# A change to a kernel

A Trainium2 kernel in raw Bass. Each change is traced through the code before it is run; then its result is given, and at the end why.

## The inputs

From the reference program:

~~~python
kernel_name = 'mk_seq_postln_d1_jaxref_r8_e10f01'
~~~

The reference program's inputs, by name, type and shape:

~~~text
L0_attn_x: float32 [8, 512, 128]
L0_attn_Wq: float32 [128, 128]
L0_attn_bq: float32 [128]
L0_attn_Wk: float32 [128, 128]
L0_attn_bk: float32 [128]
L0_attn_Wv: float32 [128, 128]
L0_attn_bv: float32 [128]
L0_attn_Wo: float32 [128, 128]
L0_attn_bo: float32 [128]
L0_attn_phase_modulators: float32 [16, 16]
L0_attn_interference_weights: float32 [16]
L0_ffn_index_b: int32 [256]
L0_ffn_index_t: int32 [256]
L0_ffn_sw1: float32 [64, 128]
L0_ffn_sb1: float32 [64]
L0_ffn_sw2: float32 [64, 128]
L0_ffn_sb2: float32 [64]
L0_ffn_sw3: float32 [128, 64]
L0_ffn_sb3: float32 [128]
L0_ffn_s_ln_g: float32 [64]
L0_ffn_s_ln_b: float32 [64]
L0_ffn_sg_w: float32 [1, 128]
L0_ffn_sg_b: float32 [1]
L0_ffn_eg_w: float32 [8, 128]
L0_ffn_eg_b: float32 [8]
L0_ffn_exp_bias: float32 [8]
L0_ffn_ew1: float32 [8, 64, 128]
L0_ffn_eb1: float32 [8, 64]
L0_ffn_ew2: float32 [8, 64, 128]
L0_ffn_eb2: float32 [8, 64]
L0_ffn_ew3: float32 [8, 128, 64]
L0_ffn_eb3: float32 [8, 128]
L0_ffn_sel_ln_g: float32 [64]
L0_ffn_sel_ln_b: float32 [64]
~~~

## The kernel

This version passes the check below. Parts that the changes do not touch are left out, as marked.

~~~python
from contextlib import ExitStack
import numpy as np
import concourse.bass as bass
from concourse import mybir
ALU = mybir.AluOpType
ACT = mybir.ActivationFunctionType
AX = mybir.AxisListType
F32 = mybir.dt.float32
F32R = mybir.dt.float32r
I32 = mybir.dt.int32
I16 = mybir.dt.int16
BF16 = mybir.dt.bfloat16
P = 128
B, S, E = 8, 512, 128
H, D = 16, 8
W = 16
HID = 64
EXPERTS = 8
M = 256
NB = 4
NG = B // NB
T = S // P
GT = NB * T
NT = B * T
UNITS = NG * H
L = 32
SCALE = float(1.0 / np.sqrt(D))
# ... lines 28 to 32 left out
SLOTS = 3
W_GROUPS = [(0, 3), (3, 3), (6, 3), (9, 3), (12, 3), (15, 1)]
WA = W - 1
X_COLS = NB * S
SHARED_B = 2
ACT_LAST = T * X_COLS - (NB - SHARED_B) * S
PIECES = T + 1
LOG2_E = float(np.log2(np.e))
# ... lines 41 to 55 left out
NWG = len(W_GROUPS)
GROUP_AT = [0, 1, 2, 3, 5, 4]
FIRST_OF = {w0: g for g, (w0, n) in enumerate(W_GROUPS)}
LAST_OF = {w0 + n - 1: g for g, (w0, n) in enumerate(W_GROUPS)}
# ... lines 60 to 67 left out
A = D + 1
VPAD = (SLOTS - 1) * A
LOOP_TILES, LOOP_CHUNKS = 2, GT // 2
# ... lines 71 to 80 left out
FF_EXP_STEP = 19
def postln_kernel(nc, a):
    with ExitStack() as ctx:
# ... lines 84 to 87 left out
        x_group = sb("x_group", [P, NB * S])
        comb = sb("comb", [P, NT, E])
        s_t = sb("s_t", [P, 2, T * NB * S])
        x_rows = s_t[:, 1, 0:NT * E].rearrange("p (j e) -> p j e", e=E)
        probs = sb("probs", [P, 2, T * NB * S])
        weighted = sb("weighted", [P, SLOTS, GT * D])
        summed = sb("summed", [P, SLOTS, GT * D])
        o_sb = sb("o_sb", [P, 2, S])
        q_t = sb("q_t", [P, S])
        k_t = sb("k_t", [P, S])
        v_t = sb("v_t", [P, S])
        m_pad = sb("m_pad", [P, T, P])
        v_pad = sb("v_pad", [P, 2, GT, A + 2 * VPAD])
        r_z = sb("r_z", [P, GT * SLOTS])
        x_y = sb("x_y", [P, X_COLS])
        x_p = sb("x_p", [P, X_COLS])
        x_next = x_p[:]
        x_2k = sb("x_2k", [P, X_COLS], BF16)
        x_n = x_2k[:].bitcast(I16)
        c2_last = sb("c2_last", [P, 2, H])
        ln_one = sb("ln_one", [P, 1])
        ident = sb("ident", [P, P])
        w_qkv = sb("w_qkv", [P, 3, E])
        b_qkv = sb("b_qkv", [P, 3, H])
        w_head = sb("w_head", [P, 2, 3, L])
        b_head = sb("b_head", [P, 2, 3])
        c2 = sb("c2", [P, W, H])
# ... lines 115 to 117 left out
        pm = probs[:, 1, 0:4 * W * H].rearrange("p (k n) -> p k n", k=4)
        w_o = sb("w_o", [P, E])
        sw12 = comb[:, NT - 1, :]
        sw12_t = sb("sw12_t", [P, 2 * HID])
        sw3 = comb[:, NT - 3:NT - 1, :].rearrange("p a (c h) -> p a c h", h=HID)
        sw3_t = sb("sw3_t", [P, 2, P])
# ... lines 124 to 142 left out
        loop_chunk = new_chunk(LOOP_TILES, from_loop_memory)
# ... lines 144 to 176 left out
        order = sb("order", [P, EXPERTS])
# ... lines 178 to 181 left out
        ones = bound[:, 0:P]
        w_sq = bound[:, P:3 * P]
        b_sq = bound[:, 3 * P:5 * P].rearrange("p (i e) -> p i e", i=2)
        by_head = bound[:, 5 * P:5 * P + 2 * H].rearrange("p (i h) -> p i h", i=2)
        w_sums = bound[:, 6 * P:8 * P]
        b_rows = bound[:, 8 * P:11 * P].rearrange("p (i e) -> p i e", i=3)
        b_own = bound[:, 11 * P:14 * P].rearrange("p (i e) -> p i e", i=3)
        row_dim = bound[:, 14 * P:14 * P + D]
        no_dim = bound[:, 15 * P:15 * P + 1]
        x_squares = probs[:, 0, 0:NT * E].rearrange("p (j e) -> p j e", e=E)
        wave = [probs[:, i // 4, (i % 4) * NB * S:(i % 4 + 1) * NB * S].rearrange("p (b k) -> p b k", b=NB) for i in range(8)]
        cos_small = x_y[:, P:P + 3 * NB].rearrange("p (i b) -> p i b", i=3)
        psum = ctx.enter_context(nc.psum_tensor("psum", [P, 8, S], F32))
        prep = psum[:, 0:4, :]
        o_ps = [psum[:, 4, :], psum[:, 5, :]]
        ot_ps = psum[:, 6, :].rearrange("p (j l) -> p j l", l=L)
# ... lines 198 to 206 stand in the diff
                 "qa_ready st_done st_copied exp_done pv_done o_copied ot_done rz_done norm_done sum_done comb_done chain "
                 "ffw_turned ffw_ready xr_loaded xb_ready cs_ready x1_ready x1_stored y2_ready out_stored "
                 "ff_pe1 ff_pe2 ff_pe3 ff_pe4 ff_pe6 ff_pe7 ff_dve1 ff_dve3 ff_dve4 ff_dve5 ff_dve6 ff_exp "
                 "x1b_ready stats_ready rstd_chain rstd_ready ln_ready x1_act tt_act piece_ready piece_used piece_chain u_act y2_act").split()
        s = {n: sem(n) for n in names}
        x_dram = a["L0_attn_x"].rearrange("b (t p) e -> p (b t) e", p=P)
        out_dram = a["out"].rearrange("b (t p) e -> p (b t) e", p=P)
        x1_dram = a["x1"].rearrange("(j p) e -> p j e", p=P)
        def on_all(ap, n):
            return ap.rearrange("(o n) -> o n", o=1).broadcast_to([P, n])
# ... lines 217 to 220 left out
        def one_way(eng):
            eng.wait_ge(s["flag_ready"], 1)
# ... lines 223 to 233 left out
        def cos_pe(pe):
            with pe.Fori(0, UNITS) as u:
                pe.wait_ge(s["c_staged"], u + 1)
                pe.wait_ge(s["c_free"], u + 1)
                pe.wait_ge(s["xg_loaded"], u // H * 16 + 16)
# ... lines 239 to 279 left out
        def cos_dve(dve):
            with dve.Fori(0, UNITS) as u:
# ... lines 282 to 284 left out
                nc.vector.tensor_scalar(k_t[:], prep[:, 1, :], b_head[:, 0, 1:2], None, ALU.add).then_inc(s["c_qkv"], 1)
                dve.wait_ge(s["c_vturned"], u + 1)
                nc.vector.tensor_copy(v_pad[:, 0, :, VPAD:VPAD + A].rearrange("p (b t) e -> p t b e", b=NB),
                                      prep[:, 3, :].rearrange("p (t b l) -> p t b l", t=T, b=NB)[:, :, :, 0:A]).then_inc(s["c_v"], 1)
                for qt in range(T):
# ... lines 290 to 293 left out
                    with dve.Fori(0, W) as w:
# ... lines 295 to 306 left out
                        nc.vector.tensor_scalar(wave[1], wave[1], float(np.pi), None, ALU.min).then_inc(s["c_angle"], 1)
                        dve.wait_ge(s["c_cos"], t1)
                        link(nc.vector.tensor_tensor(wave[2], wave[2], wave[0], ALU.mult))
                        nc.vector.tensor_reduce(cos_small[:, 0, :], wave[2], AX.X, ALU.max, negate=True).then_inc(s["c_max"], 1)
# ... lines 311 to 319 left out
                    nc.vector.tensor_copy(cos_small[:, 2, 0:1], cos_small[:, 1, 0:1]).then_inc(s["c_sum"], 1)
                    dve.wait_ge(s["c_turned"], n1)
                    nc.vector.tensor_copy(wave[5], psum[:, 4:8, :]).then_inc(s["c_copied"], 1)
                    dve.wait_ge(s["c_out"], n1)
                    g, h = u // H, u % H
                    nc.vector.tensor_copy(
                        comb[:, bass.ds(g * GT + qt, NB, T), bass.ds(h * D, D)],
                        prep[:, 0, 0:NB * D].rearrange("p (b d) -> p b d", d=D)).then_inc(s["c_tile"], 1)
                dve.wait_ge(s["c_tile"], u * T + T)
                nc.vector.tensor_copy(cos_small[:, 2, 0:1], cos_small[:, 1, 0:1]).then_inc(s["comb_done"], 1)
                nc.vector.tensor_copy(cos_small[:, 2, 1:2], cos_small[:, 1, 1:2]).then_inc(s["c_free"], 1)
# ... lines 331 to 339 stand in the diff
                    .then_inc(s["i_loaded"], 16)
            sp.wait_ge(s["sw3_zeroed"], 1)
            for dst, name in ((w_o[:], "L0_attn_Wo"), (sw12[0:HID, :], "L0_ffn_sw1"), (sw12[HID:P, :], "L0_ffn_sw2"),
                              (sw3[:, 0, 0, :], "L0_ffn_sw3"), (sw3[:, 1, 1, :], "L0_ffn_sw3")):
                sp.dma_start(dst, a[name]).then_inc(s["ffw_loaded"], 16)
            for i, at, name, n in ((BO, 0, "L0_attn_bo", E), (SB12, 0, "L0_ffn_sb1", HID), (SB12, HID, "L0_ffn_sb2", HID),
                                   (SB3, 0, "L0_ffn_sb3", E), (LN_S, 0, "L0_ffn_s_ln_g", HID), (LN_S, HID, "L0_ffn_s_ln_b", HID),
                                   (LN_X, 0, "L0_ffn_sel_ln_g", HID), (LN_X, HID, "L0_ffn_sel_ln_b", HID)):
                sp.dma_start(rows[:, i, at:at + n], on_all(a[name], n)).then_inc(s["ffw_loaded"], 16)
            sp.wait_ge(s["x_copied"], NT // 4)
            sp.dma_start(a["x_next"], x_next).then_inc(s["xn_stored"], 16)
            sp.wait_ge(s["xn_stored"], 16)
            fast = one_way(sp)
            with sp.If(fast == 1):
                sp.wait_ge(s["proj_done"], H)
                sp.dma_start(x_group[:], a["x_next"]).then_inc(s["xg_loaded"], 16)
            with sp.Else():
                sp.wait_ge(s["c_proj"], H)
                sp.dma_start(x_group[:], a["x_next"]).then_inc(s["xg_loaded"], 16)
            with sp.Fori(0, LOOP_CHUNKS) as k:
                tile = bass.ds(k * LOOP_TILES, LOOP_TILES)
                sp.dma_start(loop_chunk.xr, x_dram[:, tile, :]).then_inc(s["xr_loaded"], 16)
                sp.wait_ge(s["x1_ready"], k + 1)
                sp.dma_start(x1_dram[:, tile, :], loop_chunk.x1).then_inc(s["x1_stored"], 16)
                sp.wait_ge(s["y2_ready"], k + 2)
                sp.dma_start(out_dram[:, tile, :], loop_chunk.y).then_inc(s["out_stored"], 16)
            with sp.If(fast == 1):
                sp.wait_ge(s["proj_done"], UNITS)
                sp.dma_start(x_bo, x_dram[:, GT:NT, :]).then_inc(s["xr_loaded"], 16)
            with sp.Else():
                sp.wait_ge(s["c_proj"], UNITS)
                sp.dma_start(x_bo, x_dram[:, GT:NT, :]).then_inc(s["xr_loaded"], 16)
            sp.wait_ge(s["e_zeroed"], 1)
            for dst, src in ((ew[:, 0, :, :], a["L0_ffn_ew1"].rearrange("(c e) h d -> (e h) c d", c=EC)),
# ... lines 374 to 381 left out
                sp.dma_start(dst, src).then_inc(s["e_loaded"], 16)
            for ready, act_ready, dram, src, stored in (("x1_ready", "x1_act", x1_dram, rest.x1, "x1_stored"),
                                                        ("y2_ready", "y2_act", out_dram, rest.y, "out_stored")):
                n = HALF * TAIL_TILES
                sp.wait_ge(s[ready], LOOP_CHUNKS + HALF + (1 if ready == "y2_ready" else 0))
                sp.dma_start(dram[:, GT:GT + n, :], src[:, 0:n, :]).then_inc(s[stored], 16)
                sp.wait_ge(s[act_ready], TAIL_CHUNKS - HALF)
                sp.dma_start(dram[:, GT + n:NT, :], src[:, n:GT, :]).then_inc(s[stored], 16)
            sp.wait_ge(s["x1_stored"], ALL_STORED)
            sp.wait_ge(s["out_stored"], ALL_STORED)
        @block.gpsimd
        def _(pool):
            nc.gpsimd.memset(ident[:], 0.0).then_inc(s["masks_zeroed"], 1)
            nc.gpsimd.memset(minus_half[:], -0.5)
            nc.gpsimd.memset(quarter[:], 0.25)
            nc.gpsimd.memset(w_head[:], 0.0).then_inc(s["masks_zeroed"], 1)
            pool.wait_ge(s["masks_zeroed"], 2)
            nc.gpsimd.affine_select(out=ident[:], in_=ident[:], compare_op=ALU.not_equal, fill=1.0, base=0,
                                    pattern=[[-1, P]], channel_multiplier=1).then_inc(s["masks_ready"], 1)
            def stage(n, p, done=s["staged"]):
                h = n % H
                nc.gpsimd.tensor_copy(w_head[:, p, :, 0:D], w_qkv[:, :, bass.ds(h * D, D)])
                if done is s["c_staged"]:
                    nc.gpsimd.tensor_copy(c2_head[:, p, :], c2[:, :, bass.ds(h, 1)])
                nc.gpsimd.tensor_copy(b_head[:, p, :], b_qkv[:, :, bass.ds(h, 1)]).then_inc(done, 1)
            def rstd_pool(k, norm):
                ch, n, base = loop_chunk, k * NORMS + norm + 1, (k * NORMS + norm) * 4
                var, y, t = ch.var, ch.rstd, ch.nt
# ... lines 410 to 413 left out
                nc.gpsimd.tensor_tensor(var, sq_e, sq_o, ALU.add).then_inc(s["rstd_chain"], 1)
# ... lines 415 to 417 left out
                nc.gpsimd.tensor_scalar(var, var, 1.0 / (HID if norm == 1 else E), EPS, ALU.mult, ALU.add).then_inc(s["rstd_chain"], 1)
# ... lines 419 to 421 left out
                nc.gpsimd.tensor_tensor(var, var, t, ALU.add).then_inc(s["rstd_chain"], 1)
                pool.wait_ge(s["rstd_chain"], base + 4)
                nc.gpsimd.tensor_tensor(y, var, minus_half[:], ALU.pow).then_inc(s["rstd_ready"], 1)
            def add_rows(ch, k, loaded):
                pool.wait_ge(s["xr_loaded"], loaded)
                nc.gpsimd.tensor_tensor(ch.xb, ch.xr, rows[:, BO:BO + 1, :].broadcast_to([P, ch.k, E]), ALU.add) \
                    .then_inc(s["xb_ready"], 1)
            def add_sb3(ch, k, ready=None):
                pool.wait_ge(*(ready or (s["x1_ready"], k + 1)))
# ... lines 431 to 439 stand in the diff
            fast = one_way(pool)
            with pool.If(fast == 1):
                for g in range(NG):
                    if g == 1:
                        pool.wait_ge(s["ffw_loaded"], 16 * 13)
                    with pool.Fori(g * H // 2, (g + 1) * H // 2) as i:
                        for half in range(2):
                            pool.wait_ge(s["exp_done"], (i * 2 + half) * WA + 1)
                            stage(i * 2 + half + 1, 1 - half)
                            if g == 1 and half == 0:
                                k = i - H // 2
                                pool.wait_ge(s["comb_done"], H)
                                pool.wait_ge(s["y2_ready"], k + 1)
                                nc.gpsimd.tensor_copy(comb_chunk, comb[:, bass.ds(k * LOOP_TILES, LOOP_TILES), :]) \
                                    .then_inc(s["cs_ready"], 1)
                                add_rows(loop_chunk, k, k * 16 + 16)
                                rstd_pool(k, 0)
                                add_sb3(loop_chunk, k)
                            if g == 1 and half == 1:
                                rstd_pool(i - H // 2, 1)
# ... lines 460 to 466 stand in the diff
                pool.wait_ge(s["ffw_loaded"], 16 * 13)
                with pool.Fori(0, LOOP_CHUNKS) as k:
                    pool.wait_ge(s["c_free"], UNITS + 1)
                    pool.wait_ge(s["y2_ready"], k + 1)
                    nc.gpsimd.tensor_copy(comb_chunk, comb[:, bass.ds(k * LOOP_TILES, LOOP_TILES), :]) \
                        .then_inc(s["cs_ready"], 1)
                    add_rows(loop_chunk, k, k * 16 + 16)
# ... lines 474 to 478 left out
            nc.gpsimd.tensor_tensor(x_bo, x_bo, rows[:, BO:BO + 1, :].broadcast_to([P, GT, E]), ALU.add).then_inc(s["xb_ready"], 1)
            pool.wait_ge(s["i_ready"], 1)
            pool.wait_ge(s["x1_stored"], ALL_STORED)
# ... lines 482 to 487 left out
            pool.wait_ge(s["out_stored"], ALL_STORED)
            for j in range(MT):
                pool.indirect_dma_start(a["out"].rearrange("b t e -> (b t) e"), bass.IndirectOffsetOnAxis(index[:, 2, j:j + 1], 0),
                                        moe.y[:, j, :], None).then_inc(s["scattered"], 16)
            pool.wait_ge(s["scattered"], 16 * MT)
        @block.scalar
        def _(act):
            act.dma_start(pm[:, 0, :], on_all(a["L0_attn_phase_modulators"].rearrange("w h -> (w h)"), W * H)) \
                .then_inc(s["pm_loaded"], 16)
# ... lines 497 to 538 stand in the diff
                    exp_of_h(loop_chunk, k)
            def copy_tile(stage, c, done, n=TAIL_TILES):
                ch, k, t0 = chunk_of(c)
                act.wait_ge(s[f"ff_pe{stage}"], k + 1)
                nc.scalar.activation(ch.tt[:, 0:n, :].rearrange("p k e -> p (k e)"), tail_bank(stage, c)[:, 0:n * E], ACT.Copy) \
                    .then_inc(s[done], 1)
            def scale_tiles(src, dst, chunks, done):
                for c in chunks:
                    for j in range(c * TAIL_TILES, (c + 1) * TAIL_TILES):
                        last = nc.scalar.activation(dst[:, j, :], src[:, j, :], ACT.Identity, bias=tail.shift[:, j, :],
                                                    scale=tail.rstd[:, j, :])
# ... lines 550 to 555 left out
            nc.scalar.activation(gate_t, psum[:, 3, 0:G], ACT.Copy).then_inc(s["ew_ready"], 1)
# ... lines 557 to 563 left out
            nc.scalar.activation(gates, gates, ACT.Exp, scale=-1.0).then_inc(s["m_act"], 1)
            act.wait_ge(s["m_dve"], 3)
            nc.scalar.activation(moe.e, moe.h[:, :, 0:HID], ACT.Exp, scale=-1.0).then_inc(s["m_act"], 1)
            act.wait_ge(s["m_dve"], 4)
            nc.scalar.activation(pair, pair, ACT.Exp).then_inc(s["m_act"], 1)
# ... lines 569 to 574 left out
        def piece_dve(dve, n, op, u, p, h):
# ... lines 576 to 578 left out
            scale = c2_last[:, w - (WA - 1), h:h + 1]
            at, y, t = x_n[:, 0:cols], x_y[:, 0:cols], x_p[:, 0:cols]
            if op == 0:
                dve.wait_ge(s["piece_ready"], piece + 1)
                nc.vector.tensor_scalar(at, scores, scale, LOWEST_Y, ALU.mult, ALU.max).then_inc(s["piece_chain"], 1)
# ... lines 584 to 590 left out
            if op == 3:
                dve.wait_ge(s["piece_used"], piece + 1)
# ... lines 593 to 606 left out
        def piece_pe(pe, n, u):
            pe.wait_ge(s["piece_ready"], u * PIECES + (n + 2))
            if n == 0:
                pe.wait_ge(s["o_copied"], max(u * NWG + 1, 2))
            wg, kt = (NWG - 1, n) if n < T else (LAST_OF[WA - 1], T - 1)
            c0 = VPAD if n < T else VPAD - A * SLOT_OF[WA - 1]
            for b in range(NB) if n < T else range(SHARED_B, NB):
                at = b * S if n < T else (b - SHARED_B) * S
                last = nc.tensor.matmul(products_of(u, wg)[L * b:L * b + SLOTS * A, :],
# ... lines 616 to 638 stand in the diff
                for b in range(NB):
                    last = nc.tensor.matmul(banks(qt)[:, b, :], q_t[L * b:L * b + D, qt * P:(qt + 1) * P],
# ... lines 641 to 658 stand in the diff
                    last = nc.tensor.matmul(banks(kt)[:, b, :], k_t[L * b:L * b + R_AUG, kt * P:(kt + 1) * P],
                                            q_t[L * b:L * b + R_AUG, :], start=True, stop=True)
                last.then_inc(s["st_done"], 1)
# ... lines 662 to 668 stand in the diff
                nc.vector.tensor_scalar(k_t[:], prep[:, 1, :], b_head[:, p, 1:2], None, ALU.add).then_inc(s["qkv_ready"], 1)
            if 2 <= step < 2 + T:
                qt = step - 2
                dve.wait_ge(s["scores_done"], n * T + (qt + 1))
                nc.vector.tensor_reduce(m_pad[:, qt, :].rearrange("p (b l) -> p b l", l=L)[:, :, R_M:R_M + 1],
                                        banks(qt), AX.X, ALU.max, negate=True).then_inc(s["max_done"], 1)
            if step == 2 + T:
                dve.wait_ge(s["mrow_done"], n + 1)
                nc.vector.tensor_copy(v_pad[:, p, :, VPAD:VPAD + A].rearrange("p (b t) e -> p t b e", b=NB),
                                      prep[:, 1, :].rearrange("p (t b l) -> p t b l", t=T, b=NB)[:, :, :, 0:A])
                dve.wait_ge(s["qkv_ready"], n + 1)
# ... lines 680 to 690 stand in the diff
            if stage == 1:
                for j in range(ch.k):
                    last = nc.tensor.transpose(tile_of(bank, j), source[:, j, :], ident[:])
                last.then_inc(s["ff_pe1"], 1)
            if stage == 2:
                pe.wait_ge(s["ff_dve1"], k + 1)
                for j in range(ch.k):
                    last = nc.tensor.matmul(tile_of(bank, j), ch.tt[:, j, :], w_o[:], start=True, stop=True)
# ... lines 699 to 729 left out
        def rstd_of(link, ch, n):
            var, y, t = ch.var, ch.rstd, ch.nt
# ... lines 732 to 904 left out
        def tail_dve(dve):
# ... lines 906 to 961 left out
            done = tail.part(0, GT + MT)
            link(tile_stats(done, done.xb))
            rstd_of(link, done, E)
            shifts(done)
            for ch, k in chunks[:HALF]:
                scaled(ch, ch.xb, ch.y).then_inc(s["y2_ready"], 1)
            experts = tail.part(GT, MT)
# ... lines 969 to 998 stand in the diff
                    n1 = v * NWG + (at + 1)
                    pe.wait_ge(s["o_copied"], n1 + 2)
                    pe.wait_ge(s["norm_done"], n1)
                    for qt in range(T):
                        last = nc.tensor.transpose(psum[:, 6, qt * P:(qt + 1) * P],
                                                   o_sb[:, at % 2, qt * P:(qt + 1) * P], ident[:])
                    last.then_inc(s["ot_done"], 1)
                for u in range(UNITS):
                    g, p, k = u // H, u % 2, (u - H) // 2
                    def ff_step(m):
                        if g == 1 and m in FF_STEPS:
# ... lines 1010 to 1012 left out
                            if stage in (1, 6):
                                pe.wait_ge(s["st_copied"], min(u + 1, UNITS - 1) * T + T)
                            ff_pe(pe, stage, loop_chunk, k, ff_bank, comb_chunk)
                    for w in range(WA):
                        for v, n in due(u, w, PRODUCT_STEPS, LAST_PRODUCT_STEPS):
                            piece_pe(pe, n, v)
                        pe.wait_ge(s["exp_done"], u * WA + (w + 1))
                        if w in FIRST_OF:
                            wg = FIRST_OF[w]
                            pe.wait_ge(s["o_copied"], max(u * NWG + (wg + 1 if wg >= 2 else 2 * wg), 2))
# ... lines 1023 to 1031 left out
                        last.then_inc(s["pv_done"], 1)
# ... lines 1033 to 1048 left out
            pe.wait_ge(s["y2_ready"], LOOP_CHUNKS + 1)
# ... lines 1050 to 1059 left out
                    ch, k, t0 = chunk_of(c)
                    ready = {3: (s["x1_act"], c - HALF + 1), 4: (s["tt_act"], c - HALF + 1)}[stage] if stage in (3, 4) and c >= HALF else None
                    ff_pe(pe, stage, ch, k, tail_bank(stage, c), comb[:, t0:t0 + ch.k, :], ready)
            experts_down_pe(pe)
        @block.vector
        def _(dve):
            nc.vector.memset(half_pi[:], float(np.pi / 2))
            nc.vector.memset(ln_one[:], float(np.log(EXP2_ONE))).then_inc(s["piece_ready"], 1)
# ... lines 1068 to 1073 stand in the diff
            dve.wait_ge(s["c2_step"], 1)
            nc.vector.tensor_scalar(pm[:, 1, :], pm[:, 1, :], MAGIC, None, ALU.subtract).then_inc(s["c2_step"], 1)
            dve.wait_ge(s["c2_step"], 2)
            for i, part in enumerate(TWO_PI_PARTS):
                nc.vector.scalar_tensor_tensor(out=pm[:, 0, :], in0=pm[:, 1, :], scalar=-part, in1=pm[:, 0, :],
                                               op0=ALU.mult, op1=ALU.add).then_inc(s["c2_step"], 1)
# ... lines 1080 to 1097 stand in the diff
                                         b_rows.rearrange("p i (h d) -> p i h d", d=D), by_dim, ALU.mult))
# ... lines 1099 to 1110 stand in the diff
                dve.wait_ge(s["r_max"], 1)
                link(nc.vector.scalar_tensor_tensor(out=w_sums, in0=w_sums, scalar=x_sq[:, NT:NT + 1],
                                                    in1=b_sq.rearrange("p i e -> p (i e)"), op0=ALU.mult, op1=ALU.add))
                link(nc.vector.tensor_reduce(by_head, w_sums.rearrange("p (i h d) -> p i h d", i=2, d=D), AX.X, ALU.add))
                link(nc.vector.tensor_tensor(by_head[:, 0, :], by_head[:, 0, :], by_head[:, 1, :], ALU.mult))
                link(nc.vector.tensor_reduce(by_head[:, 1, 0:1], by_head[:, 0, :], AX.X, ALU.max))
# ... lines 1117 to 1154 stand in the diff
                def copy_products(v, at):
                    wg = GROUP_AT[at]
                    if wg == NWG - 1:
                        dve.wait_ge(s["piece_used"], v * PIECES + (T + 1))
                    else:
                        dve.wait_ge(s["pv_done"], v * WA + (sum(W_GROUPS[wg]) + 3))
                        if wg == LAST_OF[WA - 1]:
                            dve.wait_ge(s["piece_used"], v * PIECES + (PIECES + 1))
                    nc.vector.tensor_copy(o_sb[:, at % 2, :], products_of(v, wg)).then_inc(s["o_copied"], 1)
                def weigh(v, at):
# ... lines 1165 to 1169 left out
                    nc.vector.reciprocal(rz, ot[:, :, :, D]).then_inc(s["rz_done"], 1)
                    dve.wait_ge(s["rz_done"], n1 * 2 - 1)
                    nc.vector.tensor_tensor(rz, rz, iw[:, w0:w0 + n].rearrange("p (o r) -> p o r", o=1)
                                            .broadcast_to([P, GT, n]), ALU.mult).then_inc(s["rz_done"], 1)
                    dve.wait_ge(s["rz_done"], n1 * 2)
                    dst = (weighted if at else summed)[:, 0:n, :]
                    dve.wait_ge(s["sum_done"], v * NWG + max(at, 1))
                    nc.vector.tensor_tensor(
                        dst.rearrange("p r (j d) -> p j r d", d=D), ot[:, :, :, 0:D],
                        rz.rearrange("p j (r o) -> p j r o", o=1).broadcast_to([P, GT, n, D]),
                        ALU.mult).then_inc(s["norm_done"], 1)
                    if at:
                        dve.wait_ge(s["norm_done"], n1 + 1)
                        nc.vector.tensor_tensor(summed[:, 0:n, :], summed[:, 0:n, :], dst, ALU.add) \
                            .then_inc(s["sum_done"], 1)
                    if at == NWG - 1:
                        vg, h = v // H, v % H
                        dve.wait_ge(s["sum_done"], v * NWG + NWG)
                        nc.vector.tensor_tensor(weighted[:, 0, :], summed[:, 0, :], summed[:, 1, :], ALU.add) \
                            .then_inc(s["sum_done"], 1)
                        dve.wait_ge(s["sum_done"], v * NWG + (NWG + 1))
# ... lines 1191 to 1231 left out
def kernel(**inputs):
# ... lines 1233 to 1238 left out
    for name in _INS:
        x = _np.ascontiguousarray(inputs[name])
        arrays[f"in_{name}_dram"] = x
        args[name] = nc.dram_tensor(f"in_{name}_dram", x.shape, _mybir.dt.from_np(x.dtype), kind="ExternalInput").ap()
    args["x1"] = nc.dram_tensor("x1_dram", (4096, 128), _mybir.dt.float32, kind="Internal").ap()
    args["x_next"] = nc.dram_tensor("x_next_dram", (128, 2048), _mybir.dt.float32, kind="Internal").ap()
    args["out"] = nc.dram_tensor("out_0_dram", _OUT, _mybir.dt.float32, kind="ExternalOutput").ap()
# ... lines 1246 to 1248 left out
~~~

## The check

Each version is built for the chip and then run in the instruction-level simulator with its race detector on. The run must end, and the outputs must be finite and agree with the reference within bounds. A version can fail by a data race, a semaphore race, a deadlock, NaN or inf, wrong values, a read of memory that it has not written, or a refusal by the build. The simulator fills memory that was never written with NaN and refuses most reads of bytes that still belong to an earlier tile.

## Change 1, to the kernel above

~~~diff
--- before.py
+++ after.py
@@ -198,9 +198,9 @@
         ff_bank = psum[:, 3, :]
         def products_of(v, wg):
             return psum[:, 7, :] if wg == NWG - 1 else o_ps[(v * (NWG - 1) + wg) % 2]
-        names = ("x_loaded x2_loaded sw3_zeroed w_loaded ffw_loaded pm_loaded xg_loaded masks_zeroed b_loaded masks_ready xn_stored "
+        names = ("x_loaded_0 x_loaded_1 x_loaded_2 x_loaded_3 x2_loaded w_staged qk_projected w_summed_copied sw3_zeroed w_loaded ffw_loaded pm_loaded xg_loaded masks_zeroed b_loaded masks_ready xn_stored "
                  "i_loaded i_ready e_loaded e_zeroed ew_turned ew_ready gathered scattered m_pe m_dve m_act "
-                 "x_squared b_step st_shared  r_ready r_max ones_ready w_summed bound_chain flag_ready "
+                 "x_squared b_step r_ready r_max ones_ready w_summed bound_chain flag_ready "
                  "c_free c_staged c_proj c_qkv c_vturned c_v c_scores c_angle c_cos c_max c_exp c_sum c_turned "
                  "c_copied c_out c_tile c_chain "
                  "c2_step cos_done x_turned x_copied staged proj_done qkv_ready scores_done max_done mrow_done "
@@ -331,9 +331,8 @@
         block = ctx.enter_context(nc.Block())
         @block.sync
         def _(sp):
-            sp.dma_start(x_rows[:, 0:GT, :], x_dram[:, 0:GT, :]).then_inc(s["x_loaded"], 16)
-            for i, name in enumerate(("L0_attn_bq", "L0_attn_bk", "L0_attn_bv")):
-                sp.dma_start(b_rows[:, i, :], on_all(a[name], E)).then_inc(s["b_loaded"], 16)
+            for b in range(NB):
+                sp.dma_start(x_rows[:, b * T:(b + 1) * T, :], x_dram[:, b * T:(b + 1) * T, :]).then_inc(s[f"x_loaded_{b}"], 16)
             sp.dma_start(x_rows[:, GT:NT, :], x_dram[:, GT:NT, :]).then_inc(s["x2_loaded"], 16)
             for i, name in enumerate(("L0_ffn_index_b", "L0_ffn_index_t")):
                 sp.dma_start(index[:, i, :], a[name].rearrange("(j p) -> p j", p=P), allow_slow_non_contiguous=True) \
@@ -431,9 +430,9 @@
                 nc.gpsimd.tensor_tensor(ch.x1b, ch.x1, rows[:, SB3:SB3 + 1, :].broadcast_to([P, ch.k, E]), ALU.add) \
                     .then_inc(s["x1b_ready"], 1)
             pool.wait_ge(s["w_loaded"], 16 * 3)
+            nc.gpsimd.tensor_copy(w_head[:, 0, :, 0:D], w_qkv[:, :, 0:D]).then_inc(s["w_staged"], 1)
             pool.wait_ge(s["b_step"], B_LINKS)
-            pool.wait_ge(s["c2_step"], 7)
-            stage(0, 0)
+            nc.gpsimd.tensor_copy(b_head[:, 0, :], b_qkv[:, :, 0]).then_inc(s["staged"], 1)
             pool.wait_ge(s["r_ready"], 1)
             nc.gpsimd.partition_all_reduce(x_sq[:, NT:NT + 1], x_sq[:, NT:NT + 1], P, bass.bass_isa.ReduceOp.max) \
                 .then_inc(s["r_max"], 1)
@@ -460,7 +459,8 @@
                                 rstd_pool(i - H // 2, 2)
             with pool.Else():
                 pool.wait_ge(s["st_copied"], T)
-                pool.wait_ge(s["st_shared"], T // 2)
+                pool.wait_ge(s["c2_step"], 7)
+                pool.wait_ge(s["exp_done"], 1)
                 with pool.Fori(0, UNITS) as u:
                     pool.wait_ge(s["c_free"], u + 1)
                     stage(u, 0, s["c_staged"])
@@ -497,42 +497,56 @@
             act.dma_start(iw[:], on_all(a["L0_attn_interference_weights"], W)).then_inc(s["pm_loaded"], 16)
             for i, name in enumerate(("L0_attn_Wq", "L0_attn_Wk", "L0_attn_Wv")):
                 act.dma_start(w_qkv[:, i, :], a[name]).then_inc(s["w_loaded"], 16)
+            for i, name in enumerate(("L0_attn_bq", "L0_attn_bk", "L0_attn_bv")):
+                act.dma_start(b_rows[:, i, :], on_all(a[name], E)).then_inc(s["b_loaded"], 16)
             act.wait_ge(s["c2_step"], 6)
             nc.scalar.activation(pm[:, 3, :], pm[:, 2, :], ACT.Sin, bias=half_pi[:, 0:1], scale=-1.0).then_inc(s["cos_done"], 1)
             act.preload_act_table(ACT.Exp)
-            act.wait_ge(s["x_loaded"], 16)
-            act.wait_ge(s["x2_loaded"], 16)
             for j in range(NT):
+                if j < GT and j % T == 0:
+                    act.wait_ge(s[f"x_loaded_{j // T}"], 16)
+                if j == GT:
+                    act.wait_ge(s["x2_loaded"], 16)
                 last = nc.scalar.activation(x_squares[:, j, :], x_rows[:, j, :], ACT.Square, accum_out=x_sq[:, j:j + 1])
             last.then_inc(s["x_squared"], 1)
-            for kt in range(1, T, 2):
-                act.wait_ge(s["st_done"], kt + 1)
-                nc.scalar.activation(s_t[:, 0, kt * NB * S:(kt + 1) * NB * S], psum[:, 4:8, :].rearrange("p b q -> p (b q)"),
-                                     ACT.Copy).then_inc(s["st_shared"], 1)
-            act.wait_ge(s["st_shared"], T // 2)
+            for b in range(NB):
+                act.wait_ge(s["x_turned"], NB + b + 1)
+                nc.scalar.activation(x_next[:, b * S:(b + 1) * S], psum[:, 2 + b, :], ACT.Copy).then_inc(s["x_copied"], 1)
+            act.wait_ge(s["ffw_turned"], 1)
+            nc.scalar.activation(sw12_t[:], psum[:, 6, 0:P], ACT.Copy)
+            nc.scalar.activation(sw3_t[:].rearrange("p a n -> p (a n)"), psum[:, 6, P:3 * P], ACT.Copy).then_inc(s["ffw_ready"], 1)
+            act.wait_ge(s["c2_step"], 7)
+            scales = [act.alloc_register(f"scale{n}") for n in range(2)]
+            act.reg_load(scales[0], c2[0:1, 0, 0:1].bitcast(I32))
+            for kt in range(T):
+                act.wait_ge(s["st_copied"], kt + 1)
+                last = nc.scalar.activation(probs[:, 0, kt * X_COLS:(kt + 1) * X_COLS], s_t[:, 0, kt * X_COLS:(kt + 1) * X_COLS],
+                                            ACT.Exp, scale=scales[0])
+            last.then_inc(s["exp_done"], 1)
             def exp_of_h(ch, k):
                 act.wait_ge(s["ff_dve4"], k + 1)
                 nc.scalar.activation(ch.e, ch.h[:, :, 0:HID], ACT.Exp, scale=-1.0).then_inc(s["ff_exp"], 1)
             fast = one_way(act)
-            act.wait_ge(s["c2_step"], 7)
-            scales = [act.alloc_register(f"scale{n}") for n in range(2)]
             with act.If(fast == 1):
+                def exps(u, p, i, g, first=0):
+                    act.wait_ge(s["st_copied"], u * T + T)
+                    for w in range(first, WA):
+                        act.reg_load(scales[(p + w) % 2], c2[0:1, w, bass.ds(u - g * H, 1)].bitcast(I32))
+                        if g == 1 and p * WA + w == FF_EXP_STEP:
+                            exp_of_h(loop_chunk, i - H // 2)
+                        act.wait_ge(s["pv_done"], u * WA + (w + 2))
+                        if w == WA - 1:
+                            nc.scalar.activation(probs[:, (p + w) % 2, 0:ACT_LAST], s_t[:, p, 0:ACT_LAST], ACT.Exp,
+                                                 bias=ln_one[:, 0:1], scale=scales[(p + w) % 2]).then_inc(s["exp_done"], 1)
+                            continue
+                        nc.scalar.activation(probs[:, (p + w) % 2, :], s_t[:, p, :], ACT.Exp,
+                                             scale=scales[(p + w) % 2]).then_inc(s["exp_done"], 1)
+                exps(0, 0, 0, 0, first=1)
+                exps(1, 1, 0, 0)
                 for g in range(NG):
-                    with act.Fori(g * H // 2, (g + 1) * H // 2) as i:
+                    with act.Fori(max(g * H // 2, 1), (g + 1) * H // 2) as i:
                         for p in range(2):
-                            u = i * 2 + p
-                            act.wait_ge(s["st_copied"], u * T + T)
-                            for w in range(WA):
-                                act.reg_load(scales[(p + w) % 2], c2[0:1, w, bass.ds(u - g * H, 1)].bitcast(I32))
-                                if g == 1 and p * WA + w == FF_EXP_STEP:
-                                    exp_of_h(loop_chunk, i - H // 2)
-                                act.wait_ge(s["pv_done"], u * WA + (w + 2))
-                                if w == WA - 1:
-                                    nc.scalar.activation(probs[:, (p + w) % 2, 0:ACT_LAST], s_t[:, p, 0:ACT_LAST], ACT.Exp,
-                                                         bias=ln_one[:, 0:1], scale=scales[(p + w) % 2]).then_inc(s["exp_done"], 1)
-                                    continue
-                                nc.scalar.activation(probs[:, (p + w) % 2, :], s_t[:, p, :], ACT.Exp,
-                                                     scale=scales[(p + w) % 2]).then_inc(s["exp_done"], 1)
+                            exps(i * 2 + p, p, i, g)
             with act.Else():
                 cos_act(act)
                 with act.Fori(0, LOOP_CHUNKS) as k:
@@ -616,23 +630,36 @@
                                         v_pad[:, u % 2, b * T + kt, c0:c0 + SLOTS * A],
                                         x_p[:, at:at + S], start=(n == 0), stop=(n == T - 1 or (n == T and u < UNITS - 1)))
             last.then_inc(s["piece_used"], 1)
+        def turn_x(pe, g, b, bank):
+            for j in range(T):
+                last = nc.tensor.transpose(psum[:, bank, j * P:(j + 1) * P], x_rows[:, g * GT + b * T + j, :], ident[:])
+            last.then_inc(s["x_turned"], 1)
         def prep_pe(pe, step, n, p, group, first=False):
             def banks(j):
                 return psum[:, 4:8, :] if first and j % 2 else prep
             if step == 1:
-                pe.wait_ge(s["staged"], n + 1)
+                pe.wait_ge(*((s["w_staged"], 1) if first else (s["staged"], n + 1)))
                 if not first:
                     pe.wait_ge(s["st_copied"], n * T)
                 if not first:
                     pe.wait_ge(s["xg_loaded"], group * 16 + 16)
                 for i in range(3):
                     for b in range(NB):
-                        last = nc.tensor.matmul(prep[L * b:L * b + L, i, :], w_head[:, p, i, :],
+                        if first and i == 0:
+                            pe.wait_ge(s["x_copied"], b + 1)
+                        last = nc.tensor.matmul(psum[L * b:L * b + L, 5 if first and i == 2 else i, :], w_head[:, p, i, :],
                                                 x_group[:, b * S:(b + 1) * S], start=True, stop=True)
+                    if first and i == 1:
+                        last.then_inc(s["qk_projected"], 1)
                 last.then_inc(s["proj_done"], 1)
+                if first:
+                    pe.wait_ge(s["ones_ready"], 1)
+                    nc.tensor.matmul(psum[:, 7, 0:2 * E], ones, w_sq, start=True, stop=True).then_inc(s["w_summed"], 1)
             if 2 <= step < 2 + T:
                 qt = step - 2
-                if qt == 0 or (first and qt == 1):
+                if first and qt == 1:
+                    pe.wait_ge(s["w_summed_copied"], 1)
+                elif qt == 0:
                     pe.wait_ge(s["qkv_ready"], n + 1)
                 else:
                     pe.wait_ge(s["max_done"], n * T + (qt - 1 if first else qt))
@@ -641,18 +668,36 @@
                                             k_t[L * b:L * b + D, :], start=True, stop=True)
                 last.then_inc(s["scores_done"], 1)
             if step == 2 + T:
-                pe.wait_ge(s["max_done"], n * T + T)
+                pe.wait_ge(s["max_done"], n * T + T - int(first))
                 for qt in range(T):
                     nc.tensor.transpose(prep[:, 1, qt * P:(qt + 1) * P], v_t[:, qt * P:(qt + 1) * P], ident[:])
+                if first:
+                    pe.wait_ge(s["x2_loaded"], 16)
+                    for b in range(2):
+                        turn_x(pe, 1, b, 2 + b)
+                    pe.wait_ge(s["max_done"], T)
                 for qt in range(T):
                     last = nc.tensor.transpose(prep[:, 0, qt * P:(qt + 1) * P], m_pad[:, qt, :], ident[:])
                 last.then_inc(s["mrow_done"], 1)
+                if first:
+                    for b in range(2, NB):
+                        turn_x(pe, 1, b, 2 + b)
+                    pe.wait_ge(s["ffw_loaded"], 16 * 13)
+                    nc.tensor.transpose(psum[:, 6, 0:P], sw12, ident[:])
+                    nc.tensor.transpose(psum[:, 6, P:2 * P], sw3[:, 0, :, :].rearrange("p a h -> p (a h)"), ident[:])
+                    nc.tensor.transpose(psum[:, 6, 2 * P:3 * P], sw3[:, 1, :, :].rearrange("p a h -> p (a h)"), ident[:]) \
+                        .then_inc(s["ffw_turned"], 1)
             if 4 + T <= step < 4 + 2 * T:
                 kt = step - 4 - T
-                if kt == 0 or (first and kt == 1):
+                if kt == 0:
                     pe.wait_ge(s["qa_ready"], n + 1)
+                    if first:
+                        pe.wait_ge(s["x_copied"], NB + 2)
+                elif first and kt == 1:
+                    pe.wait_ge(s["x_copied"], 2 * NB)
+                    pe.wait_ge(s["ffw_ready"], 1)
                 elif first:
-                    pe.wait_ge(s["st_shared" if kt % 2 else "st_copied"], kt // 2)
+                    pe.wait_ge(s["st_copied"], kt - 1)
                 else:
                     pe.wait_ge(s["st_copied"], n * T + kt)
                 for b in range(NB):
@@ -662,7 +707,16 @@
         def prep_dve(dve, step, n, p, first=False):
             def banks(j):
                 return psum[:, 4:8, :] if first and j % 2 else prep
-            if step == 1:
+            if step == 1 and first:
+                dve.wait_ge(s["staged"], 1)
+                dve.wait_ge(s["qk_projected"], 1)
+                nc.vector.tensor_scalar(q_t[:], prep[:, 0, :], b_head[:, p, 0:1], SCALE, ALU.add, ALU.mult)
+                nc.vector.tensor_scalar(k_t[:], prep[:, 1, :], b_head[:, p, 1:2], None, ALU.add).then_inc(s["qkv_ready"], 1)
+                dve.wait_ge(s["proj_done"], 1)
+                nc.vector.tensor_scalar(v_t[:], psum[:, 5, :], b_head[:, p, 2:3], None, ALU.add)
+                dve.wait_ge(s["w_summed"], 1)
+                nc.vector.tensor_copy(w_sums, psum[:, 7, 0:2 * E]).then_inc(s["w_summed_copied"], 1)
+            elif step == 1:
                 dve.wait_ge(s["proj_done"], n + 1)
                 nc.vector.tensor_scalar(v_t[:], prep[:, 2, :], b_head[:, p, 2:3], None, ALU.add)
                 nc.vector.tensor_scalar(q_t[:], prep[:, 0, :], b_head[:, p, 0:1], SCALE, ALU.add, ALU.mult)
@@ -680,11 +734,9 @@
                 nc.vector.tensor_tensor(q_t[:], prep[:, 0, :], q_t[:], ALU.add).then_inc(s["qa_ready"], 1)
             if 4 + T <= step < 4 + 2 * T:
                 kt = step - 4 - T
-                if not (first and kt % 2):
-                    dve.wait_ge(s["st_done"], n * T + (kt + 1))
-                    nc.vector.tensor_copy(s_t[:, p, kt * NB * S:(kt + 1) * NB * S],
-                                          banks(kt).rearrange("p b q -> p (b q)")) \
-                        .then_inc(s["st_copied"], 1 + T // 2 if first and kt == T - 2 else 1)
+                dve.wait_ge(s["st_done"], n * T + (kt + 1))
+                nc.vector.tensor_copy(s_t[:, p, kt * NB * S:(kt + 1) * NB * S],
+                                      banks(kt).rearrange("p b q -> p (b q)")).then_inc(s["st_copied"], 1)
         def tile_of(bank, j, n=E):
             return bank[:, j * E:j * E + n]
         def ff_pe(pe, stage, ch, k, bank, source=None, ready=None):
@@ -969,30 +1021,12 @@
             scaled(experts, experts.xb, experts.y).then_inc(s["m_dve"], 1)
         @block.tensor
         def _(pe):
-            def turn_x(g):
-                pe.wait_ge(s["x_loaded" if g == 0 else "x2_loaded"], 16)
-                for q in range(4):
-                    n = g * 4 + q
-                    if q >= 2:
-                        pe.wait_ge(s["x_copied"], n - 1)
-                    for j in range(4):
-                        last = nc.tensor.transpose(psum[:, 4 + q % 2, j * P:(j + 1) * P], x_rows[:, n * 4 + j, :], ident[:])
-                    last.then_inc(s["x_turned"], 1)
             pe.wait_ge(s["masks_ready"], 1)
-            turn_x(0)
-            pe.wait_ge(s["ones_ready"], 1)
-            nc.tensor.matmul(psum[:, 7, 0:2 * E], ones, w_sq, start=True, stop=True).then_inc(s["w_summed"], 1)
-            pe.wait_ge(s["x_copied"], 4)
+            for b in range(NB):
+                pe.wait_ge(s[f"x_loaded_{b}"], 16)
+                turn_x(pe, 0, b, NB + b)
             for step in range(W):
                 prep_pe(pe, step, 0, 0, 0, first=True)
-            pe.wait_ge(s["st_shared"], T // 2)
-            turn_x(1)
-            pe.wait_ge(s["ffw_loaded"], 16 * 13)
-            pe.wait_ge(s["x_copied"], 8)
-            nc.tensor.transpose(psum[:, 7, 0:P], sw12, ident[:])
-            nc.tensor.transpose(psum[:, 7, P:2 * P], sw3[:, 0, :, :].rearrange("p a h -> p (a h)"), ident[:])
-            nc.tensor.transpose(psum[:, 7, 2 * P:3 * P], sw3[:, 1, :, :].rearrange("p a h -> p (a h)"), ident[:]) \
-                .then_inc(s["ffw_turned"], 1)
             fast = one_way(pe)
             with pe.If(fast == 1):
                 def turn_products(v, at):
@@ -1068,6 +1102,16 @@
             nc.vector.memset(comb[:, NT - 3:NT - 1, :], 0.0).then_inc(s["sw3_zeroed"], 1)
             nc.vector.memset(m_pad[:], 0.0).then_inc(s["xg_loaded"], 16)
             nc.vector.memset(ones, 1.0)
+            for e in range(EXPERTS):
+                nc.vector.memset(order[:, e:e + 1], float(EXPERTS - e))
+            nc.vector.memset(v_pad[:], 0.0)
+            nc.vector.memset(r_z[:], 0.0).then_inc(s["pv_done"], 3)
+            nc.vector.memset(loop_chunk.var, 0.0).then_inc(s["norm_done"], 1)
+            nc.vector.memset(summed[:], 0.0).then_inc(s["sum_done"], 1)
+            nc.vector.memset(loop_chunk.nt, 0.0).then_inc(s["y2_ready"], 1)
+            nc.vector.memset(cos_small[:], 0.0).then_inc(s["c_free"], 1)
+            nc.vector.memset(loop_chunk.rstd, 0.0).then_inc(s["x1_stored"], 16)
+            nc.vector.memset(loop_chunk.mean, 0.0).then_inc(s["out_stored"], 16)
             dve.wait_ge(s["pm_loaded"], 32)
             nc.vector.tensor_scalar(iw[:], iw[:], 1.0 / W, None, ALU.mult)
             nc.vector.tensor_scalar(pm[:, 1, :], pm[:, 0, :], float(1 / (2 * np.pi)), MAGIC, ALU.mult, ALU.add).then_inc(s["c2_step"], 1)
@@ -1080,18 +1124,15 @@
                 dve.wait_ge(s["c2_step"], 3 + i)
             nc.vector.scalar_tensor_tensor(out=pm[:, 2, :], in0=pm[:, 0, :], scalar=-1.0, in1=pm[:, 0, :],
                                            op0=ALU.mult, op1=ALU.max).then_inc(s["c2_step"], 1)
-            dve.wait_ge(s["cos_done"], 1)
-            nc.vector.tensor_tensor(c2[:].rearrange("p w h -> p (w h)"), pm[:, 3, :], pm[:, 3, :], ALU.mult).then_inc(s["c2_step"], 1)
-            def copy_x(g):
-                for q in range(4):
-                    dve.wait_ge(s["x_turned"], g * 4 + q + 1)
-                    nc.vector.tensor_copy((x_group[:], x_next)[g][:, q * S:(q + 1) * S], psum[:, 4 + q % 2, :]).then_inc(s["x_copied"], 1)
             by_batch = ident[:].rearrange("p (b l) -> p b l", l=L)
             dve.wait_ge(s["masks_ready"], 1)
             link = Linked(dve, s["b_step"], 0)
             link(nc.vector.tensor_reduce(row_dim, by_batch[:, :, 0:D].rearrange("p b d -> p d b"), AX.X, ALU.add))
             link(nc.vector.tensor_reduce(no_dim, row_dim, AX.X, ALU.add))
             nc.vector.tensor_scalar(no_dim, no_dim, -1.0, 1.0, ALU.mult, ALU.add)
+            for b in range(NB):
+                dve.wait_ge(s["x_turned"], b + 1)
+                nc.vector.tensor_copy(x_group[:, b * S:(b + 1) * S], psum[:, NB + b, :]).then_inc(s["x_copied"], 1)
             dve.wait_ge(s["b_loaded"], 16 * 3)
             by_dim = row_dim.rearrange("p (i o d) -> p i o d", i=1, o=1).broadcast_to([P, 3, H, D])
             link(nc.vector.tensor_tensor(b_own.rearrange("p i (h d) -> p i h d", d=D),
@@ -1099,12 +1140,11 @@
             link(nc.vector.tensor_reduce(b_qkv[:], b_own.rearrange("p i (h d) -> p i h d", d=D), AX.X, ALU.add))
             link(nc.vector.tensor_scalar(b_qkv[:, 1:3, :], b_qkv[:, 1:3, :], no_dim, None, ALU.add))
             assert link.n == B_LINKS, link.n
-            copy_x(0)
             dve.wait_ge(s["w_loaded"], 16 * 3)
             w_qk = w_qkv[:, 0:2, :].rearrange("p i e -> p (i e)")
             nc.vector.tensor_tensor(w_sq, w_qk, w_qk, ALU.mult).then_inc(s["ones_ready"], 1)
-            dve.wait_ge(s["w_summed"], 1)
-            nc.vector.tensor_copy(w_sums, psum[:, 7, 0:2 * E])
+            dve.wait_ge(s["cos_done"], 1)
+            nc.vector.tensor_tensor(c2[:].rearrange("p w h -> p (w h)"), pm[:, 3, :], pm[:, 3, :], ALU.mult).then_inc(s["c2_step"], 1)
             def bound_of_scores():
                 link = Linked(dve, s["bound_chain"], 0)
                 link(nc.vector.tensor_tensor(b_sq, b_rows[:, 0:2, :], b_rows[:, 0:2, :], ALU.mult))
@@ -1117,38 +1157,20 @@
                 nc.vector.tensor_scalar(flag[:], by_head[:, 1, 0:1], COS_ONE / (4 * SCALE * SCALE), None, ALU.is_le) \
                     .then_inc(s["flag_ready"], 1)
             for step in range(W):
+                if step == 2 + T:
+                    bound_of_scores()
+                    dve.wait_ge(s["c2_step"], 7)
+                    nc.vector.tensor_scalar(c2_last[:], c2[:, WA - 1:W, :], LOG2_E, None, ALU.mult).then_inc(s["piece_used"], 1)
                 prep_dve(dve, step, 0, 0, first=True)
                 if step == 3:
                     dve.wait_ge(s["x_squared"], 1)
                     nc.vector.tensor_reduce(x_sq[:, NT:NT + 1], x_sq[:, 0:NT], AX.X, ALU.max).then_inc(s["r_ready"], 1)
-                if step == 1:
-                    nc.vector.memset(v_pad[:], 0.0)
-                    nc.vector.memset(r_z[:], 0.0).then_inc(s["pv_done"], 3)
-                    nc.vector.memset(loop_chunk.var, 0.0).then_inc(s["norm_done"], 1)
-                    nc.vector.memset(summed[:], 0.0).then_inc(s["sum_done"], 1)
-                    nc.vector.memset(loop_chunk.nt, 0.0).then_inc(s["y2_ready"], 1)
-                    nc.vector.memset(cos_small[:], 0.0).then_inc(s["c_free"], 1)
-                    nc.vector.memset(loop_chunk.rstd, 0.0).then_inc(s["x1_stored"], 16)
-                    nc.vector.memset(loop_chunk.mean, 0.0).then_inc(s["out_stored"], 16)
-                if step == 8:
-                    bound_of_scores()
-            for e in range(EXPERTS):
-                nc.vector.memset(order[:, e:e + 1], float(EXPERTS - e))
             dve.wait_ge(s["i_loaded"], 32)
             nc.vector.scalar_tensor_tensor(out=index[:, 2, :], in0=index[:, 0, :], scalar=float(S), in1=index[:, 1, :],
                                            op0=ALU.mult, op1=ALU.add).then_inc(s["i_ready"], 1)
-            copy_x(1)
-            dve.wait_ge(s["x_copied"], 8)
-            nc.vector.memset(psum[:, 4:6, :], 0.0)
+            dve.wait_ge(s["st_copied"], T)
+            nc.vector.memset(r_z[:], 0.0).then_inc(s["o_copied"], 2)
             dve.wait_ge(s["xn_stored"], 16)
-            dve.wait_ge(s["ffw_turned"], 1)
-            nc.vector.tensor_copy(sw12_t[:], psum[:, 7, 0:P])
-            nc.vector.tensor_copy(sw3_t[:].rearrange("p a n -> p (a n)"), psum[:, 7, P:3 * P]).then_inc(s["ffw_ready"], 1)
-            dve.wait_ge(s["ffw_ready"], 1)
-            nc.vector.memset(psum[:, 7, :], 0.0).then_inc(s["o_copied"], 2)
-            dve.wait_ge(s["c2_step"], 7)
-            nc.vector.tensor_scalar(c2_last[:], c2[:, WA - 1:W, :], LOG2_E, None, ALU.mult).then_inc(s["piece_used"], 1)
-            dve.wait_ge(s["st_shared"], T // 2)
             dve.wait_ge(s["piece_used"], 1)
             fast = one_way(dve)
             with dve.If(fast == 1):
~~~

### Trace

1. Hunks in order.
 - Names: `x_loaded` becomes `x_loaded_0..3`; `w_staged`, `qk_projected`, `w_summed_copied` appear; `st_shared` goes.
 - sp: x arrives in four DMAs; the bias DMAs leave sp.
 - Pool: `stage(0, 0)` is split into a `w_head` copy (`w_staged`) and a `b_head` copy (`staged`); its Else gains `c2_step` 7 and `exp_done` 1.
 - ACT: bias DMAs, per-batch waits, `x_next` and `ffw` copies from PSUM, the first exp (unit 0, w=0) before the branch, and `exps` with units 0 and 1 peeled.
 - PE: `turn_x(pe, g, b, bank)`; first prep puts v in bank 5 and weight sums in bank 7; x group 1 and ffw turns move inside step 6.
 - DVE first prep: q and k first, then v, then `w_sums`; every score tile is copied by DVE.
 - DVE setup: memsets move to the start, the `c2` square moves later, `bound_of_scores` moves to step 6, `c2_last` moves earlier, and the zero memsets of banks 4, 5 and 7 go.

2. Load and first turn. `x_rows[:, b * T:(b + 1) * T, :]` uses T=4, so b=0 gives tiles 0..3 and b=3 gives 12..15. `turn_x(pe, 0, b, NB + b)` writes banks 4..7 from tiles `b * T + j` after `x_loaded_b` 16. Each DMA has its own semaphore, so the warning in the Trainium skill (DMA: Bandwidth & Descriptors) about two in-flight DMAs filling one count does not apply. DVE copies `psum[:, NB + b, :]` after `x_turned` b+1. Indices agree.

3. First projection. Does a matmul overwrite a bank that still holds turned x? With i=0 the PE waits `x_copied` 1, 2, 3, 4 before batches 0..3 and writes bank 0; i=1 writes bank 1; i=2 writes bank 5, after `x_copied` 4. Bank 7 takes `w_sq` sums later still. `w_head` is ready by `w_staged`, whose copy follows the memset through `masks_zeroed` 2. Closed by the four `x_copied` waits.

4. DVE step 1. q and k are read after `qk_projected` (last i=1 matmul), while PE writes bank 5: a different bank. `staged` 1 covers `b_head[:, 0, :]`, shape [P,3] from `b_qkv[:, :, 0]`, after `b_step` reaches B_LINKS. v reads bank 5 after `proj_done` 1; `w_sums` reads bank 7 after `w_summed` 1. Score qt=0 writes banks 0..3 after `qkv_ready` 1; qt=1 writes banks 4..7 after `w_summed_copied` 1, which follows both the bank 5 and the bank 7 reads on DVE. That same wait also covers `v_t` for the later transposes. qt=2 waits `max_done` 1, qt=3 waits 2. No bank is shared.

5. Step 6 on PE. `max_done` 3 means qt=2 has left banks 0..3, while qt=3 may still be read from banks 4..7. v transposes go to bank 1 and x group 1 batches 0, 1 to banks 2, 3: safe. Then `max_done` 4 precedes `m_pad` transposes into bank 0, batches 2, 3 into banks 4, 5, and ffw into bank 6 after 13 DMAs (5+8=13). ACT reads `psum[:, 2 + b, :]` after `x_turned` 5..8, and bank 6 after `ffw_turned` 1. DVE reads banks 0 and 1 meanwhile. These are disjoint banks.

6. Second use of the banks. kt=0 writes banks 0..3 after `qa_ready` 1 (banks 0, 1 read) and `x_copied` 6 (banks 2, 3 read). kt=1 writes banks 4..7 after `x_copied` 8 and `ffw_ready` 1. kt=2 waits `st_copied` 1, kt=3 waits 2. Each is the tile two trips back. Closed.

7. `x_copied` and its two incrementers: can a wait be met by either? DVE gives 1..4; ACT gives 5..8 only after `x_turned` 5, which PE issues after waiting `x_copied` 4. The groups are ordered. sp waits `NT // 4` = 8 before storing `x_next`, and DVE waits `xn_stored` 16 before the branch, thus before pieces write `x_p`.

8. The early exp. ACT writes `probs[:, 0, ...]` in four pieces after `st_copied` 1..4; slot 0 earlier held `x_squares`, written by ACT itself, and `x_squared` is waited by DVE before those copies. `pm` is in slot 1 and is consumed by `c2_step` 7, which ACT waits before `reg_load`. One increment gives `exp_done` 1. Then w=1 waits `pv_done` 3, met by the initial 3; w=2 waits 4. `exps(1, 1, ...)` covers unit 1, the Fori runs 1..7 then 8..15: 32 units, none repeated. Register parity `(p + w) % 2` is 0 for the early one. In the Else, pool waits `exp_done` 1 before `c_staged`, so cosine writes to probs follow the exp.

9. Removed zero fills. Product matmuls write 27 of every 32 partitions, while `copy_products` reads all 128 of banks 4, 5, 7. Who wrote partitions 27..31? kt=3 scores have `kt * P:(kt + 1) * P` as 128 output partitions in all of banks 4..7, so they hold finite values. After transposing, they become columns past `SLOTS * A`, which `weigh` does not take. The PE's first product waits `o_copied` 2, incremented after `st_copied` T, so no read is overrun. No NaN comes from here.

10. Deadlock. DVE step 3 needs `x_squared`; ACT needs `c2_step` 6 and x loads, both earlier. DVE step 6 needs `r_max`; pool needs `r_ready` from step 3. `c2_step` 7 needs `cos_done`, given by ACT before squares. PE's `ffw_loaded` wait needs sp, which needs only `sw3_zeroed`. No cycle.

11. Moved buffers. `bound` is 16P = 2048 columns and its definition is left out. If it lay over `x_p`, ACT's `x_next` write would be unordered with `bound_of_scores`; the printed lines do not show that. Over `x_y`, the early `cos_small` memset precedes `w_sq` on DVE, with DVE's own `c2_step` waits between them. The old order (loop-memory memsets before the bound at step 8) already keeps `b_rows` and `w_sums` apart from those. `w_sums` is read after scores that waited `w_summed_copied`. `c2_last` reads after `c2_step` 7.

12. Weighing. No printed line yields a fault on any schedule. The riskiest new access is the full-bank product copy without a zero fill, closed by the kt=3 scores over 128 partitions and `o_copied` after `st_copied` T; the remaining doubt is the hidden placement of `bound`. The forecast is that it passes.

Verdict before the run: it passes the check (chance of passing: 77 in 100).

### Result

The version passed the check.

## Why change 1 passed

A near version failed with a data race:

~~~text
PsumBankConflict: PSUM bank conflict (core 0): PE WRITE(psum) and the earlier DVE READ(psum) both use PSUM bank 2, partitions 0-31, and nothing orders them: the earlier instruction is DVE instruction #43 and engine PE is only synchronized with DVE instructions through #42.
Prior Instruction I-14497 : DVE TensorScalarPtr wait:S[proj_done]>=1 out=[dt.float32@v_t_set:[[512, 128], [1, 512]]] in=[dt.float32@psum_set+1024:[[4096, 128], [1, 512]], dt.float32@b_head_set+2:[[6, 128], [1, 1]]] op0=AluOpType.add reverse0=False op1=AluOpType.bypass reverse1=False apply_transpose=False is_tensor_scalar_addr=False is_scalar_tensor_tensor=False is_tensor_tensor_scan=False negate_second_output=False 
[cut]
~~~

From that version to this one (the hunks that bear on the fault; 3 others are left out):

~~~diff
--- before.py
+++ after.py
@@ -648,5 +648,5 @@
                         if first and i == 0:
                             pe.wait_ge(s["x_copied"], b + 1)
-                        last = nc.tensor.matmul(prep[L * b:L * b + L, i, :], w_head[:, p, i, :],
+                        last = nc.tensor.matmul(psum[L * b:L * b + L, 5 if first and i == 2 else i, :], w_head[:, p, i, :],
                                                 x_group[:, b * S:(b + 1) * S], start=True, stop=True)
                     if first and i == 1:
@@ -715,5 +714,5 @@
                 nc.vector.tensor_scalar(k_t[:], prep[:, 1, :], b_head[:, p, 1:2], None, ALU.add).then_inc(s["qkv_ready"], 1)
                 dve.wait_ge(s["proj_done"], 1)
-                nc.vector.tensor_scalar(v_t[:], prep[:, 2, :], b_head[:, p, 2:3], None, ALU.add)
+                nc.vector.tensor_scalar(v_t[:], psum[:, 5, :], b_head[:, p, 2:3], None, ALU.add)
                 dve.wait_ge(s["w_summed"], 1)
                 nc.vector.tensor_copy(w_sums, psum[:, 7, 0:2 * E]).then_inc(s["w_summed_copied"], 1)
~~~

The place most easily broken is the first projection. DVE now signals `qkv_ready` after the q and k reads alone and reads v later, while PE starts score qt=0 into banks 0 to 3 on `pe.wait_ge(s["qkv_ready"], n + 1)`. The line that keeps this right is `psum[L * b:L * b + L, 5 if first and i == 2 else i, :]`, matched by DVE's `psum[:, 5, :]`: v lies outside banks 0 to 3. Bank 5 is next written by qt=1, which waits `w_summed_copied`, raised by the `w_sums` copy that DVE issues after the v read.

The near version kept v in `prep[:, 2, :]`. Its message names that read, DVE #43 with `proj_done` and `psum_set+1024` (two banks of 512), against a PE write of bank 2, with PE synchronized only through #42. That fits the `k_t` instruction carrying `qkv_ready`; the PE writer is likely the qt=0 score matmul. In the old kernel the v read came first, before `qkv_ready`, and protected the bank.

The rule comes from the message and from the PSUM page of the Trainium skill: two engines must not use one bank and quadrant unordered.

The passing run also agrees with the `x_copied`, `max_done` and `ffw_ready` waits, which clear some of the banks before their next writers. No chip run of this version is shown.

The trace in hindsight. The forecast was right. Step 4 decided it: v in bank 5 keeps the late read apart from score qt=0, and `w_summed_copied` follows both the bank 5 and bank 7 reads. Step 11's "`bound` is 16P = 2048 columns" is a guess: the printed slices reach only 15 * 128 + 1 = 1921, and the definition is left out. Step 9's "which `weigh` does not take" leans partly on left-out lines of `weigh`, although the printed `ot` uses fit it. The race-free pass settles the doubt whether `bound` shares `x_p` with the unordered ACT write of `x_next`.

To carry over. When a ready signal is moved ahead of one of several PSUM reads, check that the late read's bank lies outside everything the released engine reads or writes next, and that another engine's later use of the bank waits for a signal that proves that read complete, such as an increment on the read itself or on a later compute instruction of its engine (not on a trailing nop).
